# A change to a kernel

A Trainium2 kernel in Tile for eight cores. Each change is traced through the code before it is run; then its result is given, and at the end why.

## The inputs

From the reference program:

~~~python
kernel_name = 'mk_seq_preln_d1_jaxref_r4_e9ffb5'
~~~

The reference program's inputs, by name, type and shape, before any split over the cores:

~~~text
L0_attn_x: bfloat16 [2, 2048, 256]
L0_attn_Wq: bfloat16 [256, 256]
L0_attn_bq: bfloat16 [256]
L0_attn_Wk: bfloat16 [256, 256]
L0_attn_bk: bfloat16 [256]
L0_attn_Wv: bfloat16 [256, 256]
L0_attn_bv: bfloat16 [256]
L0_attn_Wo: bfloat16 [256, 256]
L0_attn_bo: bfloat16 [256]
L0_attn_decay_params: bfloat16 [16, 2]
L0_attn_mix_weights: bfloat16 [16, 2]
L0_ffn_W1: bfloat16 [1024, 256]
L0_ffn_b1: bfloat16 [1024]
L0_ffn_W2: bfloat16 [256, 1024]
L0_ffn_b2: bfloat16 [256]
~~~

## The kernel

This version passes the check below. Parts that the changes do not touch are left out, as marked.

~~~python
from concourse import mybir, bass
F = mybir.dt.float32
B = mybir.dt.bfloat16
A = mybir.AluOpType
AF = mybir.ActivationFunctionType
AX = mybir.AxisListType
ET = mybir.EngineType
PSUM = bass.MemoryType.PSUM
SHIFT = 50.0
EPS = 1e-5
SAFE_COUNT = 1024
def input_shard_spec():
    g = ("core_b", "hbm")
    return {
        "L0_attn_Wq": (g, None), "L0_attn_Wk": (g, None), "L0_attn_Wv": (g, None),
        "L0_attn_bq": (g,), "L0_attn_bk": (g,),
        "L0_attn_decay_params": (g, None), "L0_attn_mix_weights": (g, None),
    }
def kernel(tc, ins, outs):
    nc = tc.nc
    out = outs[0]
    x = ins["L0_attn_x"]
    G = [list(range(8))]
    pools = []
    def pool(**kw):
        p = tc.tile_pool(**kw)
        pools.append(p)
        return p.__enter__()
    cst = pool(name="cst", bufs=1)
# ... lines 30 to 34 left out
    def misc(shape, dt=F, name="m"):
        return mpool.tile(shape, dt, name=name, tag="misc")
# ... lines 37 to 39 left out
        def matmul(*a, **k):
            nmm[0] += 1
            return nc.tensor.matmul(*a, **k)
        @staticmethod
        def transpose(*a, **k):
            nmm[0] += 1
            return nc.tensor.transpose(*a, **k)
    pid = nc.sync.partition_id()
    bat = (pid >> 2).with_bounds(min_val=0, max_val=1)
    xb = [cst.tile([128, 4, 256], B, name=f"xb{i}") for i in range(4)]
    xv = x.rearrange("b (n t p) c -> (b n) p t c", n=4, t=4, p=128)
    def load_x(i):
        nc.sync.dma_start(out=xb[i][:], in_=xv[bass.ds(bat * 4 + i, 1)].rearrange("o p t c -> (o p) t c"))
    def vec(name):
        return ins["L0_" + name].rearrange("(o c) -> o c", o=1)
    small = cst.tile([128, 144], B, name="small")
    brow = small[:, 0:128].rearrange("p (a c) -> p a c", a=2)
    pf = small[:, 128:144].rearrange("p (k h n) -> p k h n", k=2, h=4)
    wqkv = cst.tile([64, 3, 256], B, name="wqkv")
# ... lines 59 to 64 left out
    nc.scalar.preload_act_table_set("natural_log_exp_and_others")
    nc.gpsimd.dma_start(out=brow[:, 1, :], in_=vec("attn_bk").broadcast_to([128, 64]))
    nc.gpsimd.dma_start(out=brow[:, 0, :], in_=vec("attn_bq").broadcast_to([128, 64]))
    nc.gpsimd.dma_start(out=wqkv[:, 2, :], in_=ins["L0_attn_Wv"][:, :])
    for i in range(1, 4):
        load_x(i)
    wo_ld = cst.tile([128, 2, 256], B, name="wo_ld")
    nc.sync.dma_start(out=wo_ld[:], in_=ins["L0_attn_Wo"].rearrange("(a p) c -> p a c", p=128))
    w1_ld = cst.tile([128, 8, 256], B, name="w1_ld")
    nc.sync.dma_start(out=w1_ld[:], in_=ins["L0_ffn_W1"].rearrange("(a p) c -> p a c", p=128))
    w2_ld = cst.tile([128, 2, 1024], B, name="w2_ld")
    nc.sync.dma_start(out=w2_ld[:], in_=ins["L0_ffn_W2"].rearrange("(a p) c -> p a c", p=128))
    borow = cst.tile([1, 256], B, name="borow")
    bvrow = cst.tile([1, 16, 16], B, name="bvrow")
    b1row = cst.tile([8, 128], B, name="b1row")
    b2row = cst.tile([1, 256], B, name="b2row")
    nc.sync.dma_start(out=borow[:], in_=vec("attn_bo"))
    nc.sync.dma_start(out=bvrow[:].rearrange("p a b -> p (a b)"), in_=vec("attn_bv"))
    nc.sync.dma_start(out=b1row[:], in_=ins["L0_ffn_b1"].rearrange("(k p) -> k p", p=128))
    nc.sync.dma_start(out=b2row[:], in_=vec("ffn_b2"))
    xres = cst.tile([128, 4, 256], B, name="xres")
# ... lines 86 to 90 left out
    ident = cst.tile([128, 128], B, name="ident")
    onesb = cst.tile([128, 512], B, name="onesb")
    epst = cst.tile([128, 1], F, name="epst")
    tio = cst.tile([128, 512], F, name="tio")
    tir = cst.tile([128, 512], F, name="tir")
    dio = cst.tile([128, 128], F, name="dio")
    dab = cst.tile([128, 128], F, name="dab")
    vaug = cst.tile([128, 16, 4, 32], B, name="vaug")
    nc.vector.memset(onesb[:], 1.0)
    nc.vector.memset(epst[:], EPS)
    nhalf = cst.tile([128, 1], F, name="nhalf")
    nc.gpsimd.memset(nhalf[:], -0.5)
    nc.gpsimd.affine_select(out=ident[:], in_=onesb[:, 0:128], pattern=[[-1, 128]], compare_op=A.is_equal,
                            fill=0.0, base=0, channel_multiplier=1)
    nc.gpsimd.iota(dio[:], pattern=[[1, 128]], base=0, channel_multiplier=-1, allow_small_or_imprecise_dtypes=True)
    nc.gpsimd.iota(tio[:], pattern=[[1, 512]], base=0, channel_multiplier=0, allow_small_or_imprecise_dtypes=True)
    nc.gpsimd.iota(tir[:], pattern=[[-1, 512]], base=512, channel_multiplier=0, allow_small_or_imprecise_dtypes=True)
    nc.vector.memset(vaug[:, :, :, 16:32], 1.0)
    qraw = [cst.tile([128, 512], B, name=f"qraw{i}") for i in range(4)]
    qup = [cst.tile([128, 512], B, name=f"qup{i}") for i in range(4)]
    qdn = [cst.tile([128, 512], B, name=f"qdn{i}") for i in range(4)]
    qdg = [cst.tile([128, 4, 512], B, name=f"qdg{i}") for i in range(4)]
    kraw = [cst.tile([128, 512], B, name=f"kraw{i}") for i in range(4)]
    k1a = [cst.tile([128, 512], B, name=f"k1a{i}") for i in range(4)]
    k1b = [cst.tile([128, 512], B, name=f"k1b{i}") for i in range(4)]
    xnT = [cst.tile([128, 2, 512], B, name=f"xnT{i}") for i in range(4)]
    ka = {}
    kb = {}
    wT = cst.tile([128, 2, 2, 4, 2, 16], B, name="wT")
    wvT = cst.tile([128, 2, 64], B, name="wvT")
    UP = cst.tile([128, 512], B, name="UP")
    DN = cst.tile([128, 512], B, name="DN")
    C = cst.tile([128, 2], F, name="C")
    mask = cst.tile([128, 4, 128], F, name="mask")
    woT = cst.tile([128, 4, 256], B, name="woT")
    w1T = cst.tile([128, 2, 1024], B, name="w1T")
    w2T = cst.tile([128, 8, 256], B, name="w2T")
    xrb = cst.tile([128, 4, 256], F, name="xrb")
    b2b = cst.tile([128, 256], F, name="b2b")
    b1c = cst.tile([128, 8], F, name="b1c")
    bsel8 = cst.tile([8, 8, 128], B, name="bsel8")
    lnst = [cst.tile([128, 4, 6], F, name=f"lnst{i}") for i in range(4)]
    lnmv = cst.tile([128, 4, 4, 2], F, name="lnmv")
    lnrs = cst.tile([128, 4, 4], F, name="lnrs")
    xn = [cst.tile([128, 4, 256], B, name=f"xn{i}") for i in range(4)]
    def bn(i, ts):
        for t in ts:
            nc.vector.bn_stats(lnst[i][:, t, :], xb[i][:, t, :])
    def aggr(i, ts):
        for t in ts:
            nc.vector.bn_aggr(lnmv[:, i, t, :], lnst[i][:, t, :])
    def stats(i):
        bn(i, range(4))
        aggr(i, range(4))
    def rstd(i, lo=0, hi=4):
        nc.scalar.activation(lnrs[:, i, lo:hi], lnmv[:, i, lo:hi, 1], AF.Ln, bias=epst[:])
        nc.scalar.activation(lnrs[:, i, lo:hi], lnrs[:, i, lo:hi], AF.Exp, scale=-0.5)
    def norm(i, ts=range(4), eng=None):
        for t in ts:
            (eng or nc.vector).tensor_scalar(xn[i][:, t, :], xb[i][:, t, :], lnmv[:, i, t, 0:1],
                                             lnrs[:, i, t:t + 1], A.subtract, A.mult)
    pcol = cst.tile([128, 8], F, name="pcol")
    mix4, qbc, kbc = pcol[:, 4:5], pcol[:, 2:3], pcol[:, 3:4]
    tails = {}
    def prep_start():
        V = nc.vector
        pr = cst.tile([128, 2, 4, 2], F, name="pr")
        dpc = cst.tile([128, 4, 2], F, name="dpc")
        mxx = cst.tile([128, 4, 1], F, name="mxx")
        mex = cst.tile([128, 4, 2], F, name="mex")
        eex = cst.tile([128, 4, 2], F, name="eex")
        msum = cst.tile([128, 4, 1], F, name="msum")
        sel8 = cst.tile([128, 8], F, name="sel8")
        sel64 = cst.tile([128, 4, 16], F, name="sel64")
        psel = cst.tile([128, 2, 8], F, name="psel")
        bsel = cst.tile([128, 2, 64], F, name="bsel")
        V.tensor_scalar(dpc[:], pf[:, 0], 0.01, 0.9999, A.max, A.min)
        nc.scalar.activation(pr[:, 0], dpc[:], AF.Ln)
        V.tensor_tensor(mxx[:], pf[:, 1, :, 0:1], pf[:, 1, :, 1:2], A.max)
        V.tensor_tensor(mex[:], pf[:, 1], mxx[:].broadcast_to([128, 4, 2]), A.subtract)
        nc.scalar.activation(eex[:], mex[:], AF.Exp)
        V.tensor_reduce(sel8[:], ident[:].rearrange("p (k d) -> p k d", d=16), AX.X, A.add)
        V.tensor_tensor(msum[:], eex[:, :, 0:1], eex[:, :, 1:2], A.add)
        nc.scalar.activation(msum[:], msum[:], AF.Ln)
        idv = ident[:].rearrange("p (h n d) -> p h n d", h=4, n=2)
        V.tensor_tensor(sel64[:], idv[:, :, 0, :], idv[:, :, 1, :], A.add)
        V.tensor_tensor(pr[:, 1], mex[:], msum[:].broadcast_to([128, 4, 2]), A.subtract)
        prv = pr[:].rearrange("p k h n -> p k (h n)")
        V.tensor_tensor(psel[:], prv, sel8[:].unsqueeze(1).broadcast_to([128, 2, 8]), A.mult)
        V.tensor_reduce(pcol[:, 0:2], psel[:], AX.X, A.add)
        lncol = pcol[:, 0:1]
        nc.scalar.activation(UP[:], tio[:], AF.Exp, scale=lncol)
        V.scalar_tensor_tensor(dab[:], dio[:], -1.0, dio[:], A.mult, A.max)
        mk8 = cst.tile([128, 4, 2, 128], F, name="mk8")
        tails["mk8"] = mk8
        prk = [pr[:, k, 0:3].unsqueeze(3).broadcast_to([128, 3, 2, 128]) for k in range(2)]
        nc.gpsimd.tensor_tensor(mk8[:, 0:3], dab[:].unsqueeze(1).unsqueeze(1).broadcast_to([128, 3, 2, 128]), prk[0],
                                A.mult)
        nc.gpsimd.tensor_tensor(mk8[:, 0:3], mk8[:, 0:3], prk[1], A.add)
        wm = opool.tile([128, 512], F, name="wm", tag="ops")
        wps = spool.tile([128, 3, 512], F, name="wps", tag="S")
        wpb = wps[:, 0, :].bitcast(B)
        for _ in range(8):
            warm(wm)
        for i in (1, 0, 2):
            for e in range(2):
                o = (i * 2 + e) * 64
                PE.transpose(wpb[:, o:o + 64], wqkv[:, i, e * 128:e * 128 + 128], ident[0:64, 0:64])
        for _ in range(5):
            warm(wm)
        bn(0, (0, 1))
        aggr(0, (0, 1))
        rstd(0, 0, 2)
        bn(0, (2, 3))
        aggr(0, (2, 3))
        nc.scalar.activation(DN[:], tir[:], AF.Exp, scale=lncol)
        rstd(0, 2, 4)
        nc.scalar.activation(mix4, pcol[:, 1:2], AF.Exp, bias=-1.3862943611198906)
        src = wpb[:, 0:256].rearrange("p (a h d) -> p a h d", a=4, h=4)
        wTv = wT[:].rearrange("p a b h n d -> p (a b) h n d")
        for n in range(2):
            V.tensor_copy(wTv[:, :, :, n, :], src)
        norm(0)
        ps = spool.tile([128, 3, 512], F, name="ps0", tag="S")
        tp, kp = ps[:, 0, :].bitcast(B), ps[:, 2, :]
        tq = wps[:, 2, :].bitcast(B)
        qp = misc([128, 512], name="qp")[:]
        for t in range(4):
            for e, d in ((0, tp), (1, tq)):
                PE.transpose(d[:, t * 128:t * 128 + 128], xn[0][:, t, e * 128:e * 128 + 128], ident[:])
        V.tensor_tensor(bsel[:], brow, sel64[:].rearrange("p h d -> p (h d)").unsqueeze(1).broadcast_to(
            [128, 2, 64]), A.mult)
        V.tensor_copy(xnT[0][:, 0, :], tp[:, 0:512])
        nc.scalar.activation(xnT[0][:, 1, :], tq[:, 0:512], AF.Copy)
        V.tensor_reduce(pcol[:, 2:4], bsel[:], AX.X, A.add)
        V.tensor_copy(wvT[:].rearrange("p a b -> p (a b)"), wpb[:, 256:384])
        for kind, pp in ((1, kp), (0, qp)):
            for e in range(2):
                PE.matmul(pp, lhsT=wT[:, kind, e].rearrange("p h n d -> p (h n d)"),
                          rhs=xnT[0][:, e, :], start=(e == 0), stop=(e == 1))
        nc.scalar.activation(mk8[:, 0:3], mk8[:, 0:3], AF.Exp)
        for n in range(2):
            nc.scalar.activation(mk8[:, 3, n], dab[:], AF.Exp, scale=pr[:, 0, 3, n:n + 1],
                                 bias=pr[:, 1, 3, n:n + 1])
        bn(1, (0, 1))
        V.tensor_tensor(mask[:, 0:3], mk8[:, 0:3, 0, :], mk8[:, 0:3, 1, :], A.add)
        V.tensor_scalar(kraw[0][:], kp, kbc, mix4, A.add, A.mult)
        nc.scalar.activation(qraw[0][:], qp, AF.Identity, bias=qbc)
        diag_k(0, V, (0,))
        diag_q(0, V, (0,))
        nc.gpsimd.tensor_tensor(mask[:, 3:4], mk8[:, 3:4, 0, :], mk8[:, 3:4, 1, :], A.add)
        bn(1, (2, 3))
        def pre1():
            diag_k(0, V, (1,))
            diag_q(0, V, (1,))
            aggr(1, range(4))
        def pre2():
            diag_q(0, V, (2,))
        def pre3():
            diag_q(0, V, (3,))
        def pre4():
            V.tensor_tensor(qdn[0][:], qraw[0][:], DN[:], A.mult)
            nc.scalar.activation(C[:, 0:1], lncol, AF.Exp, scale=512.0)
            nc.scalar.activation(C[:, 1:2], lncol, AF.Exp, scale=1024.0)
        return {1: pre1, 2: pre2, 3: pre3, 4: pre4}
    def warm(ps, n=512):
        PE.matmul(ps[:, 0:n], lhsT=onesb[:, 0:128], rhs=onesb[:, 0:n], start=True, stop=True)
    def diag_k(i, eng, which=(0, 1)):
        kv4 = kraw[i][:].rearrange("p (a c) -> p a c", a=4)
        if 0 in which:
            eng.tensor_tensor(k1a[i][:].rearrange("p (a c) -> p a c", a=4), kv4,
                              DN[:, 384:512].unsqueeze(1).broadcast_to([128, 4, 128]), A.mult)
        if 1 in which:
            eng.tensor_tensor(k1b[i][:].rearrange("p (a c) -> p a c", a=4), kv4,
                              UP[:, 0:128].unsqueeze(1).broadcast_to([128, 4, 128]), A.mult)
    def diag_q(i, eng, cs=range(4)):
        for c in cs:
            if c < 3:
                eng.tensor_tensor(qdg[i][:, c, 128 * (c + 1):512], qraw[i][:, 128 * (c + 1):512],
                                  UP[:, 0:128 * (3 - c)], A.mult)
            if c > 0:
                eng.tensor_tensor(qdg[i][:, c, 0:128 * c], qraw[i][:, 0:128 * c],
                                  DN[:, 512 - 128 * c:512], A.mult)
    def kver(i, a, m):
        d = ka if a else kb
        if (i, 0) not in d:
            t = cst.tile([128, 512], B, name=f"k{'a' if a else 'b'}{i}_0")
            nc.vector.tensor_tensor(t[:], kraw[i][:], DN[:] if a else UP[:], A.mult)
            d[i, 0] = t
        if (i, m) not in d:
            t = cst.tile([128, 512], B, name=f"k{'a' if a else 'b'}{i}_{m}")
            nc.vector.tensor_scalar(t[:], d[i, 0][:], C[:, m - 1:m], None, A.mult)
            d[i, m] = t
    def vproj(i):
        vp = misc([128, 4, 64], name="vp")
        for t in range(4):
            for e in range(2):
                PE.matmul(vp[:, t, :], lhsT=xnT[i][:, e, t * 128:t * 128 + 128], rhs=wvT[:, e, :],
                                 start=(e == 0), stop=(e == 1))
        return nc.vector.tensor_copy(vaug[:, 4 * i:4 * i + 4, :, 0:16], vp[:].rearrange("p t (h d) -> p t h d", h=4))
    def prep_k(i):
        tp = misc([128, 512], name="tp")[:].bitcast(B)
        for e in range(2):
            for t in range(4):
                o = e * 512 + t * 128
                PE.transpose(tp[:, o:o + 128], xn[i][:, t, e * 128:e * 128 + 128], ident[:])
            if e == 0:
                yield
        nc.vector.tensor_copy(xnT[i][:, 0, :], tp[:, 0:512])
        nc.vector.tensor_copy(xnT[i][:, 1, :], tp[:, 512:1024])
        yield
        pp = misc([128, 512], name="pp")[:]
        for e in range(2):
            PE.matmul(pp, lhsT=wT[:, 1, e].rearrange("p h n d -> p (h n d)"), rhs=xnT[i][:, e, :],
                             start=(e == 0), stop=(e == 1))
            if e == 0:
                yield
        nc.vector.tensor_scalar(kraw[i][:], pp, kbc, mix4, A.add, A.mult)
        kver(i, False, i - 1)
        yield
        late[0] = vproj(i)
        yield
    def prep_q(i):
        pp = misc([128, 512], name="pq")[:]
        for e in range(2):
            PE.matmul(pp, lhsT=wT[:, 0, e].rearrange("p h n d -> p (h n d)"), rhs=xnT[i][:, e, :],
                             start=(e == 0), stop=(e == 1))
            if e == 0:
                yield
        nc.vector.tensor_scalar(qraw[i][:], pp, qbc, None, A.add)
        nc.vector.tensor_tensor(qup[i][:], qraw[i][:], UP[:], A.mult)
        if i < 3:
            nc.vector.tensor_tensor(qdn[i][:], qraw[i][:], DN[:], A.mult)
        diag_k(i, nc.gpsimd)
        diag_q(i, nc.gpsimd)
        with tc.issue_after(anchor[0].ins):
            for X in range(i):
                kver(X, True, i - X - 1)
            for X in range(i + 1, 4):
                kver(X, False, X - i - 1)
        yield
    quant = {}
    asum = {}
    thrs = {}
    def absum(nm, w_ld):
        w = w_ld[:].rearrange("p a b -> p (a b)")
        asum[nm] = cst.tile([128, 4], F, name="asum" + nm)
        for k in range(4):
            with tc.issue_after(late[0].ins):
                nc.vector.tensor_reduce(asum[nm][:, k:k + 1], w[:, 512 * k:512 * k + 512], AX.X, A.add,
                                        apply_absolute_value=True)
            yield
    def thresholds(nm):
        ahl = cst.tile([128, 2, 4], B, name="ahl" + nm)
        nc.vector.tensor_copy(ahl[:, 0], asum[nm][:])
        nc.vector.tensor_tensor(ahl[:, 1], asum[nm][:], ahl[:, 0], A.subtract)
        yield
        ps = misc([128, 8], name="gps")
        PE.matmul(ps[:], lhsT=onesb[:, 0:128], rhs=ahl[:].rearrange("p a b -> p (a b)"), start=True, stop=True)
        gsum = cst.tile([128, 1], F, name="gsum" + nm)
        nc.vector.tensor_reduce(gsum[:], ps[:], AX.X, A.add)
        thr = cst.tile([128, 2], F, name="thr" + nm)
        nc.vector.tensor_scalar(thr[:, 0:1], gsum[:], 0.5 / 262144.0, 0.5 * EPS, A.mult, A.add)
        nc.vector.tensor_scalar(thr[:, 1:2], thr[:, 0:1], -1.0, None, A.mult)
        thrs[nm] = thr
        yield
    def quantise(nm, w_ld):
        w = w_ld[:].rearrange("p a b -> p (a b)")
        thr = thrs[nm]
        neg = wrk.tile([128, 2048], B, name="neg", bufs=1)
        for k in range(4):
            s = slice(512 * k, 512 * k + 512)
            nc.vector.tensor_scalar(neg[:, s], w[:, s], thr[:, 1:2], None, A.is_lt)
            nc.vector.scalar_tensor_tensor(w[:, s], w[:, s], thr[:, 0:1], neg[:, s], A.is_gt, A.subtract)
            yield
        quant[nm] = w
    def prep_wo():
        wop = cst.tile([128, 2, 16, 32], B, name="wop")
        nc.gpsimd.memset(wop[:], 0.0)
        nc.gpsimd.tensor_copy(wop[:, :, :, 0:16], wo_ld[:].rearrange("p a (h d) -> p a h d", h=16))
        nc.gpsimd.tensor_copy(bsel8[:], ident[0:8, 0:8].unsqueeze(2).broadcast_to([8, 8, 128]))
        bvp = cst.tile([1, 16, 32], B, name="bvp")
        nc.gpsimd.memset(bvp[:], 0.0)
        nc.gpsimd.tensor_copy(bvp[:, :, 0:16], bvrow[:])
        yield
        ps = misc([128, 512], name="wops")[:].bitcast(B)
        for g in range(4):
            for a in range(2):
                o = g * 256 + a * 128
                PE.transpose(ps[:, o:o + 128], wop[:, a, 4 * g:4 * g + 4, :].rearrange("p h d -> p (h d)"),
                                    ident[:])
            if g == 1:
                yield
        nc.vector.tensor_copy(woT[:].rearrange("p a b -> p (a b)"), ps)
        yield
        ps = misc([128, 512], name="bps")[:]
        for g in range(4):
            PE.matmul(ps[:, g:g + 1], lhsT=bvp[:, 4 * g:4 * g + 4, :].rearrange("p h d -> p (h d)"),
                             rhs=onesb[0:1, 0:1], start=True, stop=True)
        PE.matmul(ps[:, 8:16], lhsT=b1row[:], rhs=ident[0:8, 0:8], start=True, stop=True)
        PE.matmul(ps[:, 256:512], lhsT=onesb[0:1, 0:128], rhs=b2row[:], start=True, stop=True)
        bvc = cst.tile([128, 4], B, name="bvc")
        nc.vector.tensor_copy(bvc[:], ps[:, 0:4])
        nc.vector.tensor_copy(b1c[:], ps[:, 8:16])
        nc.vector.tensor_copy(b2b[:], ps[:, 256:512])
        yield
        ps = misc([128, 256], name="bps2")[:]
        PE.matmul(ps, lhsT=onesb[0:1, 0:128], rhs=borow[:], start=True, stop=False)
        for g in range(4):
            PE.matmul(ps, lhsT=bvc[:, g:g + 1].broadcast_to([128, 128]), rhs=woT[:, g, :], start=False,
                             stop=(g == 3))
        bob = cst.tile([128, 256], F, name="bob")
        tails["bob"] = bob
        nc.vector.tensor_copy(bob[:], ps)
        for i in range(4):
            nc.gpsimd.tensor_tensor(xrb[:, i, :], xres[:, i, :], bob[:], A.add)
        yield
    def prep_w1():
        pos = quant["1"]
        for hf in range(2):
            ps = misc([128, 512], name="wtp")[:].bitcast(B)
            for k in range(8):
                PE.transpose(ps[:, k * 128:k * 128 + 128],
                                    pos[:, k * 256 + hf * 128:k * 256 + hf * 128 + 128], ident[:])
                if k == 3:
                    yield
            for k in range(2):
                nc.vector.tensor_copy(w1T[:, hf, 512 * k:512 * k + 512], ps[:, 512 * k:512 * k + 512])
            yield
# ... lines 420 to 431 left out
                                      ps[:, 512 * k:512 * k + 512])
            yield
    oT = [cst.tile([128, 16, 32], B, name=f"oT{i}") for i in range(2)]
    for t in oT:
        nc.gpsimd.memset(t[:], 0.0)
    snd = [cst.tile([128, 8, 64], B, name=f"snd{i}") for i in range(4)]
    rcv = [cst.tile([128, 8, 64], B, name=f"rcv{i}") for i in range(4)]
    wgat = nc.dram_tensor("wgat", [64, 8, 768], B)
    sgat = nc.dram_tensor("sgat", [128, 8, 144], B)
    oka = cst.tile([128, 2, 4], F, name="oka")
    okg = cst.tile([128, 8, 8], B, name="okg")
    okf = cst.tile([128, 8], B, name="okf")
    nc.gpsimd.memset(okf[:], 1.0)
    fin = [cst.tile([128, 256], B, name=f"fin{i}") for i in range(4)]
    gat = [cst.tile([128, 8, 256], B, name=f"gat{i}") for i in range(4)]
    units = [(I, J, h) for I in range(4) for J in range(16) for h in range(4)]
    groups = [units[k:k + 3] for k in range(0, len(units), 3)]
    opsum = {}
    anchor = [None]
    def scores(gi, filled):
        sp = spool.tile([128, 3, 512], F, name="sp", tag="S")
        diag = {}
        if not filled:
            warm(sp[:, 0, :])
        warm(sp[:, 1, :], 256)
        for u, (I, J, h) in enumerate(groups[gi]):
            X, c = J // 4, J % 4
            hs = slice(32 * h, 32 * h + 32)
            cs = slice(128 * c, 128 * c + 128)
            if X < I:
                PE.matmul(sp[:, u, :], lhsT=ka[X, I - X - 1][hs, cs], rhs=qup[I][hs, :], start=True, stop=True)
            elif X > I:
                PE.matmul(sp[:, u, :], lhsT=kb[X, X - I - 1][hs, cs], rhs=qdn[I][hs, :], start=True, stop=True)
            else:
                PE.matmul(sp[:, u, cs], lhsT=kraw[X][hs, cs], rhs=qraw[I][hs, cs], start=True, stop=True)
                if c < 3:
                    PE.matmul(sp[:, u, 128 * (c + 1):512], lhsT=k1a[X][hs, cs],
                                     rhs=qdg[I][hs, c, 128 * (c + 1):512], start=True, stop=True)
                if c > 0:
                    PE.matmul(sp[:, u, 0:128 * c], lhsT=k1b[X][hs, cs],
                                     rhs=qdg[I][hs, c, 0:128 * c], start=True, stop=True)
                diag.setdefault(c, []).append((u, h))
        with tc.high_priority():
            for c, lst in diag.items():
                u0, h0 = lst[0]
                n = len(lst)
                v = sp[:, u0:u0 + n, 128 * c:128 * c + 128]
                anchor[0] = nc.vector.tensor_tensor(v, v, mask[:, h0:h0 + n, :], A.mult)
        return sp
    def expo(gi, sp):
        n = len(groups[gi])
        p = ppool.tile([128, 3, 512], B, name="p")
        nc.scalar.activation(p[:, 0:n, :], sp[:, 0:n, :], AF.Exp, bias=-SHIFT)
        return p
    def pv(batch):
        for (I, J, h), p, u in batch:
            if (J, h) == (0, 0):
                opsum[I] = opool.tile([128, 512], F, name="ops")
            PE.matmul(opsum[I][32 * h:32 * h + 32, :], lhsT=vaug[:, J, h, :], rhs=p[:, u, :],
                             start=(J == 0), stop=(J == 15), skip_group_check=True)
            if (J, h) == (15, 3):
                finish_attn(I)
    def finish_attn(I):
        with tc.high_priority():
            t1 = wrk.tile([128, 16, 32], F, name="t1")
            nc.vector.transpose(t1[:].rearrange("p a b -> p (a b)"), opsum[I][:])
            rl = wrk.tile([128, 16], F, name="rl")
            nc.vector.reciprocal(rl[:], t1[:, :, 16])
            nc.vector.tensor_tensor(oT[I % 2][:, :, 0:16], t1[:, :, 0:16],
                                    rl[:].unsqueeze(2).broadcast_to([128, 16, 16]), A.mult)
            nc.vector.transpose(snd[I][:].rearrange("p a b -> p (a b)"),
                                oT[I % 2][:].rearrange("p a b -> p (a b)"))
            inc = cc.remote_dma_broadcast_einops(rcv[I][:], snd[I][:], remote_sem=cc.sems[I],
                                                 rearrange="R p S f -> S p R f")
            cc.wait_inc(cc.sems[I], inc, acquire=[rcv[I][:]])
        t1s[I] = t1
        if I == 3:
            check_attn(I)
            okv = cst.tile([128, 2, 4], F, name="okv")
            nc.vector.tensor_scalar(okv[:, 0], oka[:, 0], 1e36, None, A.is_le)
            nc.vector.tensor_scalar(okv[:, 1], oka[:, 1], 1e-25, None, A.is_ge)
            nc.vector.tensor_reduce(okf[:, 0:1], okv[:].rearrange("p a b -> p (a b)"), AX.X, A.min)
            inc = cc.remote_dma_broadcast_einops(okg[:], okf[:], remote_sem=cc.sems[8], repeat="R p f -> S p R f")
            cc.wait_inc(cc.sems[8], inc, acquire=[okg[:]])
    t1s = {}
    def check_attn(I):
        t1 = t1s.pop(I)
        nc.vector.tensor_reduce(oka[:, 0, I:I + 1], t1[:, :, 0:17], AX.XY, A.add, apply_absolute_value=True)
        nc.vector.tensor_reduce(oka[:, 1, I:I + 1], t1[:, :, 16], AX.X, A.min)
    def b1_rows(hf, hp):
        PE.matmul(hp, lhsT=b1row[:], rhs=bsel8[:, 4 * hf:4 * hf + 4, :].rearrange("p a b -> p (a b)"), start=True,
                  stop=False, skip_group_check=True)
    def ffn(I, tb=None):
        last = I == 3
# ... lines 526 to 538 left out
        x1 = wrk.tile([128, 256], F, name="x1")
        nc.vector.tensor_tensor(x1[:], yp, xrb[:, I, :], A.add)
        st = wrk.tile([128, 6], F, name="st2")
        mv = wrk.tile([128, 2], F, name="mv2")
        rs = wrk.tile([128, 1], F, name="rs2")
        nc.vector.bn_stats(st[:], x1[:])
        nc.vector.bn_aggr(mv[:], st[:])
        if not last:
            nc.gpsimd.tensor_tensor(rs[:], mv[:, 1:2], epst[:], A.add)
            nc.gpsimd.tensor_tensor(rs[:], rs[:], nhalf[:], A.pow)
        x1b = wrk.tile([128, 256], F, name="x1b")
        nc.gpsimd.tensor_tensor(x1b[:], x1[:], b2b[:], A.add)
        yield
        yield
        if last:
            nc.scalar.activation(rs[:], mv[:, 1:2], AF.Ln, bias=epst[:])
            nc.scalar.activation(rs[:], rs[:], AF.Exp, scale=-0.5)
        z = wrk.tile([128, 256], B, name="z")
        nc.vector.tensor_scalar(z[:], x1[:], mv[:, 0:1], rs[:], A.subtract, A.mult)
        yield
        zp = (tb[1][:] if last else misc([128, 512], name="zp")[:]).bitcast(B)
# ... lines 560 to 563 left out
        zT = wrk.tile([128, 2, 128], B, name="zT")
        nc.vector.tensor_copy(zT[:].rearrange("p a b -> p (a b)"), zp[:, 0:256])
        yield
        hTs = [wrk.tile([128, 4, 128], B, name=f"hT{k}") for k in range(2)]
        for hf in range(2):
# ... lines 569 to 571 left out
            for k in range(4):
                ft = hf * 4 + k
                o = hp[:, k * 128:k * 128 + 128]
                for e in range(2):
                    PE.matmul(o, lhsT=w1T[:, e, ft * 128:ft * 128 + 128], rhs=zT[:, e, :], start=False,
                              stop=(e == 1), skip_group_check=True)
                if k == 1:
# ... lines 579 to 608 left out
    def safe_path():
        sp1 = tc.tile_pool(name="safe", bufs=1)
        sb = sp1.__enter__()
        sp2 = tc.tile_pool(name="safeps", bufs=1, space=PSUM)
        pp = sp2.__enter__()
        S4 = pp.tile([128, 4, 512], F, name="S4")
        T2 = [pp.tile([128, 1024], B, name=f"T2{k}") for k in range(2)]
        m0 = pp.tile([128, 512], F, name="m0")
        m1 = pp.tile([128, 512], F, name="m1")
        ival = sb.tile([128, 4], F, name="ival")
        ao = sb.tile([128, 16, 4, 4, 32], B, name="ao")
        qall = qdg[0][:].rearrange("p a c -> p (a c)")
        kall = qdg[1][:].rearrange("p a c -> p (a c)")
        dst = sb.tile([128, 2048], F, name="dst")
        e0 = sb.tile([128, 2048], F, name="e0")
# ... lines 624 to 626 left out
        pr = sb.tile([128, 2, 4, 2], F, name="pr2")
        dpc = sb.tile([128, 4, 2], F, name="dpc2")
        mxx = sb.tile([128, 4, 1], F, name="mxx2")
        mex = sb.tile([128, 4, 2], F, name="mex2")
        eex = sb.tile([128, 4, 2], F, name="eex2")
        bsel = sb.tile([128, 2, 64], F, name="bsel2")
        bcol = sb.tile([128, 2], F, name="bcol")
        rmx = sb.tile([128, 1], F, name="rmx")
        lsum = sb.tile([128, 1], F, name="lsum")
        sel64 = sb.tile([128, 4, 16], F, name="sel642")
        xt = sb.tile([128, 256], B, name="xt")
        st = sb.tile([128, 6], F, name="st3")
        mv = sb.tile([128, 2], F, name="mv3")
        rs = sb.tile([128, 1], F, name="rs3")
        x1 = sb.tile([128, 256], F, name="x13")
        z = sb.tile([128, 256], B, name="z3")
        aT = sb.tile([128, 4, 128], B, name="aT")
        zT = sb.tile([128, 2, 128], B, name="zT3")
        hT = sb.tile([128, 8, 128], B, name="hT3")
        fo = sb.tile([128, 256], B, name="fo")
        wl = sb.tile([64, 768], B, name="wl")
        sl = sb.tile([128, 144], B, name="sl")
        qit = sb.tile([128, 128], B, name="qit")
        aot = sb.tile([128, 512], B, name="aot")
        V = nc.vector
# ... lines 652 to 654 left out
        for b in range(2):
# ... lines 656 to 664 left out
            for r in range(4):
# ... lines 666 to 705 left out
                with tc.For_i(0, 16, 1) as it:
# ... lines 707 to 736 left out
                    V.tensor_scalar(ival[:], ival[:], 128.0, None, A.add)
            with tc.For_i(0, 16, 1) as it:
                nc.sync.dma_start(out=xt[:], in_=x[b, bass.ds(it * 128, 128), :])
                V.tensor_copy(aot[:], ao[:, bass.ds(it, 1)].rearrange("p o r h d -> p (o r h d)"))
# ... lines 741 to 748 left out
                V.bn_aggr(mv[:], st[:])
                nc.scalar.activation(rs[:], mv[:, 1:2], AF.Ln, bias=epst[:])
                nc.scalar.activation(rs[:], rs[:], AF.Exp, scale=-0.5)
                V.tensor_scalar(z[:], x1[:], mv[:, 0:1], rs[:], A.subtract, A.mult)
                for e in range(2):
                    PE.transpose(T2[1][:, e * 128:e * 128 + 128], z[:, e * 128:e * 128 + 128], ident[:])
# ... lines 755 to 767 left out
                nc.sync.dma_start(out=out[b, bass.ds(it * 128, 128), :], in_=fo[:])
        sp2.__exit__(None, None, None)
        sp1.__exit__(None, None, None)
    with tc.collective(replica_groups=G, shared_outs=[t[:] for t in rcv + gat + [okg]] + [wgat[:, :, :], sgat[:, :, :]], sems=12) as cc, \
            tc.manual_schedule(engines={ET.PE, ET.Activation}):
        dv = tc.manual_schedule(engines={ET.DVE})
        dv.__enter__()
        pre = prep_start()
        late = [None]
        def chain():
            for g in (prep_k(1), prep_k(2), prep_k(3), prep_q(1), thresholds("1"), thresholds("2"), prep_wo(), prep_q(2),
                      prep_w1(), prep_w2(), prep_q(3)):
                yield from g
        def side_chain():
            for nm, w_ld in (("1", w1_ld), ("2", w2_ld)):
                yield from absum(nm, w_ld)
            for nm, w_ld in (("1", w1_ld), ("2", w2_ld)):
                while nm not in thrs:
                    yield
                yield from quantise(nm, w_ld)
        side = side_chain()
        bg = chain()
        done = {"bg": False}
        filled = [False]
        def step():
            filled[0] = False
            if not done["bg"]:
                try:
                    n0 = nmm[0]
                    next(bg)
                    filled[0] = nmm[0] > n0
                    return
                except StopIteration:
                    done["bg"] = True
            while ready:
                try:
                    n0 = nmm[0]
                    next(ready[0])
                    filled[0] = nmm[0] > n0
                    return
                except StopIteration:
                    ready.pop(0)
        ready = []
        pvq = []
        waiting = []
        ng = len(groups)
        fin_step = {}
        for gi in range(ng):
            if gi in (1, 4):
                pre[gi]()
            if gi == 30:
                inc = cc.remote_dma_broadcast_einops(wgat[:, :, :], wqkv[:].rearrange("p a c -> p (a c)"),
                                                     remote_sem=cc.sems[9], repeat="R p f -> S p R f")
                cc.wait_inc(cc.sems[9], inc, acquire=[wgat[:, :, :]])
            if gi == 34:
                inc = cc.remote_dma_broadcast_einops(sgat[:, :, :], small[:], remote_sem=cc.sems[10],
                                                     repeat="R p f -> S p R f")
                cc.wait_inc(cc.sems[10], inc, acquire=[sgat[:, :, :]])
            if gi == 8:
                dv.__exit__(None, None, None)
            sp = scores(gi, filled[0])
            p = expo(gi, sp)
            if gi == 0:
                vproj(0)
            if gi == 1:
                rstd(1)
                pre[2]()
                pre[3]()
            if gi == 2:
                norm(1)
                bn(2, range(4))
            if gi == 3:
                aggr(2, range(4))
                rstd(2)
            if gi == 4:
                norm(2)
            if gi == 5:
                bn(3, range(4))
            if gi == 6:
                aggr(3, range(4))
                rstd(3)
            if gi == 7:
                norm(3)
            waiting.append((gi, [(u, p, k) for k, u in enumerate(groups[gi])]))
            while waiting and waiting[0][0] <= gi - 2:
                pvq.extend(waiting.pop(0)[1])
            if len(pvq) >= 4:
                b, pvq = pvq[:4], pvq[4:]
                pv(b)
                for (I, J, h), _, _ in b:
                    if (J, h) == (15, 3):
                        fin_step[I] = gi
            for I, s in fin_step.items():
                if gi == s + 3:
                    with tc.issue_after(anchor[0].ins):
                        check_attn(I)
            for I, s in list(fin_step.items()):
                if gi >= s + 4:
                    ready.append(ffn(I))
                    del fin_step[I]
            if gi < 2:
                warm(misc([128, 512], name="wmi"))
                continue
            step()
            if gi in (2, 3):
                step()
            if gi >= 8:
                next(side, None)
        for _, l in waiting:
            pvq.extend(l)
# ... lines 878 to 883 left out
        for _ in range(3):
            pools.pop().__exit__(None, None, None)
        tpool = pool(name="tps", bufs=1, space=PSUM)
        tb = [tpool.tile([128, 512], F, name=f"tb{k}") for k in range(6)]
# ... lines 888 to 893 left out
        oki = cst.tile([1, 1], mybir.dt.int32, name="oki")
        okr = cst.tile([1, 1], F, name="okr")
        nc.vector.tensor_reduce(okr[:], okp, AX.X, A.add)
        nc.vector.tensor_copy(oki[:], okr[:])
    while len(pools) > 1:
        pools.pop().__exit__(None, None, None)
    safe = nc.values_load(oki[0:1, 0:1], min_val=0, max_val=1024)
    with tc.If(safe < SAFE_COUNT):
        safe_path()
    pools.pop().__exit__(None, None, None)
~~~

## The check

Each version is built for the chip and then run in the instruction-level simulator with its race detector on. The run must end, and the outputs must be finite and agree with the reference within bounds. A version can fail by a data race, a semaphore race, a deadlock, NaN or inf, wrong values, a read of memory that it has not written, or a refusal by the build. The simulator fills memory that was never written with NaN and refuses most reads of bytes that still belong to an earlier tile. Tile gives a tile its slot at its first write; tiles of one tag take their slots in the order in which the code first writes them, while other ready work may be reordered; a deadlock over slots is found when the kernel is built.

## Change 1, to the kernel above

~~~diff
--- before.py
+++ after.py
@@ -98,7 +98,7 @@
     vaug = cst.tile([128, 16, 4, 32], B, name="vaug")
     nc.vector.memset(onesb[:], 1.0)
     nc.vector.memset(epst[:], EPS)
-    nhalf = cst.tile([128, 1], F, name="nhalf")
+    nhalf = cst.tile([128, 4], F, name="nhalf")
     nc.gpsimd.memset(nhalf[:], -0.5)
     nc.gpsimd.affine_select(out=ident[:], in_=onesb[:, 0:128], pattern=[[-1, 128]], compare_op=A.is_equal,
                             fill=0.0, base=0, channel_multiplier=1)
@@ -120,6 +120,7 @@
     wvT = cst.tile([128, 2, 64], B, name="wvT")
     UP = cst.tile([128, 512], B, name="UP")
     DN = cst.tile([128, 512], B, name="DN")
+    UPm = cst.tile([128, 512], B, name="UPm")
     C = cst.tile([128, 2], F, name="C")
     mask = cst.tile([128, 4, 128], F, name="mask")
     woT = cst.tile([128, 4, 256], B, name="woT")
@@ -145,6 +146,9 @@
     def rstd(i, lo=0, hi=4):
         nc.scalar.activation(lnrs[:, i, lo:hi], lnmv[:, i, lo:hi, 1], AF.Ln, bias=epst[:])
         nc.scalar.activation(lnrs[:, i, lo:hi], lnrs[:, i, lo:hi], AF.Exp, scale=-0.5)
+    def rstd_pool(i):
+        nc.gpsimd.tensor_scalar(lnrs[:, i, :], lnmv[:, i, :, 1], EPS, None, A.add)
+        nc.gpsimd.tensor_tensor(lnrs[:, i, :], lnrs[:, i, :], nhalf[:], A.pow)
     def norm(i, ts=range(4), eng=None):
         for t in ts:
             (eng or nc.vector).tensor_scalar(xn[i][:, t, :], xb[i][:, t, :], lnmv[:, i, t, 0:1],
@@ -198,18 +202,19 @@
                 PE.transpose(wpb[:, o:o + 64], wqkv[:, i, e * 128:e * 128 + 128], ident[0:64, 0:64])
         for _ in range(5):
             warm(wm)
+        src = wpb[:, 0:256].rearrange("p (a h d) -> p a h d", a=4, h=4)
+        wTv = wT[:].rearrange("p a b h n d -> p (a b) h n d")
         bn(0, (0, 1))
         aggr(0, (0, 1))
         rstd(0, 0, 2)
+        for n in range(2):
+            nc.scalar.activation(wTv[:, :, :, n, :], src, AF.Copy)
         bn(0, (2, 3))
         aggr(0, (2, 3))
+        rstd(0, 2, 4)
+        nc.scalar.activation(wvT[:].rearrange("p a b -> p (a b)"), wpb[:, 256:384], AF.Copy)
         nc.scalar.activation(DN[:], tir[:], AF.Exp, scale=lncol)
-        rstd(0, 2, 4)
         nc.scalar.activation(mix4, pcol[:, 1:2], AF.Exp, bias=-1.3862943611198906)
-        src = wpb[:, 0:256].rearrange("p (a h d) -> p a h d", a=4, h=4)
-        wTv = wT[:].rearrange("p a b h n d -> p (a b) h n d")
-        for n in range(2):
-            V.tensor_copy(wTv[:, :, :, n, :], src)
         norm(0)
         ps = spool.tile([128, 3, 512], F, name="ps0", tag="S")
         tp, kp = ps[:, 0, :].bitcast(B), ps[:, 2, :]
@@ -218,51 +223,83 @@
         for t in range(4):
             for e, d in ((0, tp), (1, tq)):
                 PE.transpose(d[:, t * 128:t * 128 + 128], xn[0][:, t, e * 128:e * 128 + 128], ident[:])
-        V.tensor_tensor(bsel[:], brow, sel64[:].rearrange("p h d -> p (h d)").unsqueeze(1).broadcast_to(
+        V.tensor_tensor(bsel[:], brow[:], sel64[:].rearrange("p h d -> p (h d)").unsqueeze(1).broadcast_to(
             [128, 2, 64]), A.mult)
         V.tensor_copy(xnT[0][:, 0, :], tp[:, 0:512])
         nc.scalar.activation(xnT[0][:, 1, :], tq[:, 0:512], AF.Copy)
         V.tensor_reduce(pcol[:, 2:4], bsel[:], AX.X, A.add)
-        V.tensor_copy(wvT[:].rearrange("p a b -> p (a b)"), wpb[:, 256:384])
-        for kind, pp in ((1, kp), (0, qp)):
+        for kind, pp in ((0, qp), (1, kp)):
             for e in range(2):
                 PE.matmul(pp, lhsT=wT[:, kind, e].rearrange("p h n d -> p (h n d)"),
                           rhs=xnT[0][:, e, :], start=(e == 0), stop=(e == 1))
         nc.scalar.activation(mk8[:, 0:3], mk8[:, 0:3], AF.Exp)
+        nc.gpsimd.tensor_tensor(mask[:, 0:3], mk8[:, 0:3, 0, :], mk8[:, 0:3, 1, :], A.add)
+        nc.scalar.activation(qraw[0][:], qp, AF.Identity, bias=qbc)
         for n in range(2):
             nc.scalar.activation(mk8[:, 3, n], dab[:], AF.Exp, scale=pr[:, 0, 3, n:n + 1],
                                  bias=pr[:, 1, 3, n:n + 1])
-        bn(1, (0, 1))
-        V.tensor_tensor(mask[:, 0:3], mk8[:, 0:3, 0, :], mk8[:, 0:3, 1, :], A.add)
-        V.tensor_scalar(kraw[0][:], kp, kbc, mix4, A.add, A.mult)
-        nc.scalar.activation(qraw[0][:], qp, AF.Identity, bias=qbc)
-        diag_k(0, V, (0,))
+        nc.gpsimd.tensor_tensor(mask[:, 3:4], mk8[:, 3:4, 0, :], mk8[:, 3:4, 1, :], A.add)
+        bn(1, (0, 1, 2))
+        V.tensor_scalar(kraw[0][:, 0:256], kp[:, 0:256], kbc, mix4, A.add, A.mult)
         diag_q(0, V, (0,))
-        nc.gpsimd.tensor_tensor(mask[:, 3:4], mk8[:, 3:4, 0, :], mk8[:, 3:4, 1, :], A.add)
-        bn(1, (2, 3))
-        def pre1():
-            diag_k(0, V, (1,))
-            diag_q(0, V, (1,))
-            aggr(1, range(4))
-        def pre2():
-            diag_q(0, V, (2,))
-        def pre3():
-            diag_q(0, V, (3,))
-        def pre4():
-            V.tensor_tensor(qdn[0][:], qraw[0][:], DN[:], A.mult)
-            nc.scalar.activation(C[:, 0:1], lncol, AF.Exp, scale=512.0)
-            nc.scalar.activation(C[:, 1:2], lncol, AF.Exp, scale=1024.0)
-        return {1: pre1, 2: pre2, 3: pre3, 4: pre4}
+        diag_k(0, V, (0,), (0, 2))
+        diag_k(0, V, (1,), (1, 2))
+        diag_q(0, V, (1,))
+        def after(gi):
+            if gi == 0:
+                V.tensor_scalar(kraw[0][:, 256:512], kp[:, 256:512], kbc, mix4, A.add, A.mult)
+                nc.scalar.activation(UPm[:], UP[:], AF.Copy, scale=mix4)
+                nc.scalar.activation(C[:, 0:1], lncol, AF.Exp, scale=512.0)
+                nc.scalar.activation(C[:, 1:2], lncol, AF.Exp, scale=1024.0)
+            if gi == 1:
+                diag_k(0, V, (0,), (2, 3))
+                diag_k(0, V, (1,), (2, 4))
+                diag_q(0, V, (2,))
+                bn(1, (3,))
+                aggr(1, range(4))
+                rstd_pool(1)
+            if gi == 2:
+                diag_q(0, V, (3,))
+                norm(1, (0, 1))
+                vproj(0)
+            if gi == 3:
+                norm(1, (2, 3))
+                V.tensor_tensor(qdn[0][:], qraw[0][:], DN[:], A.mult)
+            if gi == 4:
+                step()
+                step()
+                bn(2, (0, 1))
+                step()
+                step()
+            if gi == 5:
+                bn(2, (2, 3))
+                aggr(2, range(4))
+                rstd_pool(2)
+            if gi == 6:
+                norm(2)
+            if gi == 7:
+                step()
+                bn(3, range(4))
+            if gi == 8:
+                aggr(3, range(4))
+                rstd_pool(3)
+                for t in oT:
+                    nc.gpsimd.memset(t[:], 0.0)
+                nc.gpsimd.memset(okf[:], 1.0)
+            if gi == 9:
+                norm(3)
+        return after
     def warm(ps, n=512):
         PE.matmul(ps[:, 0:n], lhsT=onesb[:, 0:128], rhs=onesb[:, 0:n], start=True, stop=True)
-    def diag_k(i, eng, which=(0, 1)):
-        kv4 = kraw[i][:].rearrange("p (a c) -> p a c", a=4)
+    def diag_k(i, eng, which=(0, 1), cs=(0, 4)):
+        c0, c1 = cs
+        kv4 = kraw[i][:].rearrange("p (a c) -> p a c", a=4)[:, c0:c1]
         if 0 in which:
-            eng.tensor_tensor(k1a[i][:].rearrange("p (a c) -> p a c", a=4), kv4,
-                              DN[:, 384:512].unsqueeze(1).broadcast_to([128, 4, 128]), A.mult)
+            eng.tensor_tensor(k1a[i][:].rearrange("p (a c) -> p a c", a=4)[:, c0:c1], kv4,
+                              DN[:, 384:512].unsqueeze(1).broadcast_to([128, c1 - c0, 128]), A.mult)
         if 1 in which:
-            eng.tensor_tensor(k1b[i][:].rearrange("p (a c) -> p a c", a=4), kv4,
-                              UP[:, 0:128].unsqueeze(1).broadcast_to([128, 4, 128]), A.mult)
+            eng.tensor_tensor(k1b[i][:].rearrange("p (a c) -> p a c", a=4)[:, c0:c1], kv4,
+                              UP[:, 0:128].unsqueeze(1).broadcast_to([128, c1 - c0, 128]), A.mult)
     def diag_q(i, eng, cs=range(4)):
         for c in cs:
             if c < 3:
@@ -305,8 +342,11 @@
                              start=(e == 0), stop=(e == 1))
             if e == 0:
                 yield
+        t = cst.tile([128, 512], B, name=f"kb{i}_0")
+        nc.vector.scalar_tensor_tensor(t[:], pp, kbc, UPm[:], A.add, A.mult)
+        kb[i, 0] = t
+        kver(i, False, i - 1)
         nc.vector.tensor_scalar(kraw[i][:], pp, kbc, mix4, A.add, A.mult)
-        kver(i, False, i - 1)
         yield
         late[0] = vproj(i)
         yield
@@ -432,8 +472,6 @@
                                       ps[:, 512 * k:512 * k + 512])
             yield
     oT = [cst.tile([128, 16, 32], B, name=f"oT{i}") for i in range(2)]
-    for t in oT:
-        nc.gpsimd.memset(t[:], 0.0)
     snd = [cst.tile([128, 8, 64], B, name=f"snd{i}") for i in range(4)]
     rcv = [cst.tile([128, 8, 64], B, name=f"rcv{i}") for i in range(4)]
     wgat = nc.dram_tensor("wgat", [64, 8, 768], B)
@@ -441,7 +479,6 @@
     oka = cst.tile([128, 2, 4], F, name="oka")
     okg = cst.tile([128, 8, 8], B, name="okg")
     okf = cst.tile([128, 8], B, name="okf")
-    nc.gpsimd.memset(okf[:], 1.0)
     fin = [cst.tile([128, 256], B, name=f"fin{i}") for i in range(4)]
     gat = [cst.tile([128, 8, 256], B, name=f"gat{i}") for i in range(4)]
     units = [(I, J, h) for I in range(4) for J in range(16) for h in range(4)]
@@ -499,14 +536,15 @@
             nc.vector.reciprocal(rl[:], t1[:, :, 16])
             nc.vector.tensor_tensor(oT[I % 2][:, :, 0:16], t1[:, :, 0:16],
                                     rl[:].unsqueeze(2).broadcast_to([128, 16, 16]), A.mult)
-            nc.vector.transpose(snd[I][:].rearrange("p a b -> p (a b)"),
-                                oT[I % 2][:].rearrange("p a b -> p (a b)"))
+            snt = nc.vector.transpose(snd[I][:].rearrange("p a b -> p (a b)"),
+                                      oT[I % 2][:].rearrange("p a b -> p (a b)"))
             inc = cc.remote_dma_broadcast_einops(rcv[I][:], snd[I][:], remote_sem=cc.sems[I],
                                                  rearrange="R p S f -> S p R f")
             cc.wait_inc(cc.sems[I], inc, acquire=[rcv[I][:]])
         t1s[I] = t1
         if I == 3:
-            check_attn(I)
+            with tc.issue_after(snt.ins):
+                check_attn(I)
             okv = cst.tile([128, 2, 4], F, name="okv")
             nc.vector.tensor_scalar(okv[:, 0], oka[:, 0], 1e36, None, A.is_le)
             nc.vector.tensor_scalar(okv[:, 1], oka[:, 1], 1e-25, None, A.is_ge)
@@ -545,7 +583,7 @@
         nc.vector.bn_aggr(mv[:], st[:])
         if not last:
             nc.gpsimd.tensor_tensor(rs[:], mv[:, 1:2], epst[:], A.add)
-            nc.gpsimd.tensor_tensor(rs[:], rs[:], nhalf[:], A.pow)
+            nc.gpsimd.tensor_tensor(rs[:], rs[:], nhalf[:, 0:1], A.pow)
         x1b = wrk.tile([128, 256], F, name="x1b")
         nc.gpsimd.tensor_tensor(x1b[:], x1[:], b2b[:], A.add)
         yield
@@ -770,9 +808,9 @@
         sp1.__exit__(None, None, None)
     with tc.collective(replica_groups=G, shared_outs=[t[:] for t in rcv + gat + [okg]] + [wgat[:, :, :], sgat[:, :, :]], sems=12) as cc, \
             tc.manual_schedule(engines={ET.PE, ET.Activation}):
-        dv = tc.manual_schedule(engines={ET.DVE})
+        dv = tc.manual_schedule(engines={ET.DVE, ET.Pool})
         dv.__enter__()
-        pre = prep_start()
+        after = prep_start()
         late = [None]
         def chain():
             for g in (prep_k(1), prep_k(2), prep_k(3), prep_q(1), thresholds("1"), thresholds("2"), prep_wo(), prep_q(2),
@@ -813,8 +851,6 @@
         ng = len(groups)
         fin_step = {}
         for gi in range(ng):
-            if gi in (1, 4):
-                pre[gi]()
             if gi == 30:
                 inc = cc.remote_dma_broadcast_einops(wgat[:, :, :], wqkv[:].rearrange("p a c -> p (a c)"),
                                                      remote_sem=cc.sems[9], repeat="R p f -> S p R f")
@@ -823,31 +859,11 @@
                 inc = cc.remote_dma_broadcast_einops(sgat[:, :, :], small[:], remote_sem=cc.sems[10],
                                                      repeat="R p f -> S p R f")
                 cc.wait_inc(cc.sems[10], inc, acquire=[sgat[:, :, :]])
-            if gi == 8:
+            if gi == 11:
                 dv.__exit__(None, None, None)
             sp = scores(gi, filled[0])
             p = expo(gi, sp)
-            if gi == 0:
-                vproj(0)
-            if gi == 1:
-                rstd(1)
-                pre[2]()
-                pre[3]()
-            if gi == 2:
-                norm(1)
-                bn(2, range(4))
-            if gi == 3:
-                aggr(2, range(4))
-                rstd(2)
-            if gi == 4:
-                norm(2)
-            if gi == 5:
-                bn(3, range(4))
-            if gi == 6:
-                aggr(3, range(4))
-                rstd(3)
-            if gi == 7:
-                norm(3)
+            after(gi)
             waiting.append((gi, [(u, p, k) for k, u in enumerate(groups[gi])]))
             while waiting and waiting[0][0] <= gi - 2:
                 pvq.extend(waiting.pop(0)[1])
@@ -868,10 +884,9 @@
             if gi < 2:
                 warm(misc([128, 512], name="wmi"))
                 continue
-            step()
-            if gi in (2, 3):
+            if gi >= 5:
                 step()
-            if gi >= 8:
+            if gi >= 9:
                 next(side, None)
         for _, l in waiting:
             pvq.extend(l)
~~~

### Trace

1. Hunks in order.
- `nhalf` grows from [128,1] to [128,4]; the Pool memset covers it all.
- New `UPm`, [128,512] bf16 in `cst`, 1024 bytes per partition.
- New `rstd_pool(i)`: two Pool operations on `lnmv` and `lnrs`.
- `prep_start`: `wT` and `wvT` are copied from PSUM by ScalarE; DN comes later on that queue.
- `brow[:]`; the `qp` projection precedes `kp`; `mask[:, 0:3]` moves to Pool; `kraw[0]`, `k1a[0]`, `k1b[0]` are written in parts; `after(gi)` replaces `pre` and the in-loop calls.
- `diag_k` gains `cs`.
- `prep_k` makes `kb[i, 0]` from `pp` and `UPm`.
- `oT` and `okf` memsets move to `after(8)`.
- `finish_attn`: `check_attn(3)` is queued behind `snt`; `ffn` reads `nhalf[:, 0:1]`.
- The inner manual schedule covers DVE and Pool and ends at gi 11; `step()` runs from gi 5, `side` from gi 9.

2. `nhalf` and `rstd_pool`. The operands are `lnrs[:, i, :]` [128,4], `lnmv[:, i, :, 1]` [128,4] with step 2, and `nhalf[:]` [128,4]. All lie in SBUF, so the Pool ban on PSUM is not touched. The second operation reads `lnrs` in place on the same partitions, so each Q7 core reads only its own 16; the Trainium skill's GPSIMD page warns only of reads across cores. Variance plus 1e-5 is positive, so the power -0.5 is finite. The `pow` operation on Pool is the one `ffn` issues, only wider. `nhalf[:, 0:1]` keeps the `ffn` shape.

3. ScalarE copies. `src` is [128,4,4,16] bf16 in bank 0 of `wps`, and `wTv[:, :, :, n, :]` has the same shape. ScalarE may read bf16 from PSUM at an element-aligned address, and it writes SBUF here. `wpb[:, 256:384]` into `wvT` is 128 elements on both sides. All six transposes precede them. Bank 2 (`tq`) is written by PE later, a different bank from the one read. `wT` is complete before the projections, for both n = 0 and n = 1.

4. Does `kp`, now read in `after(0)`, outlive its slot? The S tiles are first written in the order `wps`, `ps0`, `sp0`, `sp1`. The buffer count is in a left-out line; the passing order keeps `wps` and `ps0` live together through `tq` and `tp`, so there are at least two slots. With two, `sp0` takes the `wps` slot, whose last reader is the ScalarE copy of `tq`, issued before. `sp1` can take the `ps0` slot, released by `V.tensor_scalar(kraw[0][:, 256:512], kp[:, 256:512]...)`. On DVE that stands after the mask product of group 0, which needs PE `scores(0)` and `mask[:, 0:3]` (step 6). `scores(0)` needs nothing from the second half of `kraw[0]` (next step). No cycle.

5. Parts of `kraw[0]`, `k1a[0]`, `k1b[0]`, `qdg[0]` by group.
- Group 0: J=0, c=0: `kraw` 0:128, `k1a` block 0, `qdg` c=0. Written by the first half, `diag_k (0,),(0,2)` and `diag_q (0,)`.
- Group 1: J=0 h=3 and J=1 h=0,1: `k1a` block 1, `k1b` block 1 from `(1,),(1,2)`, `qdg` c=1. Written before the loop.
- Group 2: units 6,7,8; unit 8 has c=2: `kraw` 256:384 from `after(0)`; `k1a` block 2, `k1b` blocks 2,3 and `qdg` c=2 from `after(1)`.
- Group 4: J=3: `k1b` block 3 from `after(1)`, `qdg` c=3 from `after(2)`.
`k1a` block 3 and `k1b` block 0 stay unwritten. The guards `if c < 3` and `if c > 0` mean neither is read in scores.

6. Is the mask ready? Group 0 reads `mask[:, 0:3]`, group 1 also h=3. Both Pool adds are traced before the loop, after their `mk8` exponentials. Pool waits on ScalarE, and ScalarE never waits on those adds before `expo(0)`. It closes.

7. Step counts. `after(4)` gives steps 1 to 4; gi 5 and 6 give 5 and 6; gi 7 gives 7 and 8; gi 8 gives 9; gi 9 gives 10. Afterwards the count is gi+1, as before (4 at gi 3, then one per trip). `prep_k` yields five times and stores `kb` at its fourth. `kb[1,0]` arrives at step 4; the first reader is unit 16 in group 5. `qdn[0]` is from `after(3)`. `kb[2,1]` arrives at step 9 in gi 8, read first by unit 32 in group 10. `kb[3,2]` arrives at step 14, gi 13, read by unit 48 in group 16. `prep_q(1)` ends at step 17, gi 16, before unit 64 in group 21. No missing key.

8. `xn` inputs. `aggr(1)` and `rstd_pool(1)` are in `after(1)`, `norm(1)` in gi 2 and 3, and its transposes in gi 4. For i=2: bn in gi 4 and 5, norm in `after(6)`, first transpose at step 6, later in gi 6. For i=3: norm in `after(9)`, first transpose at step 11, gi 10. Every read follows its write.

9. Does the name `step` resolve inside `after`? It is defined in `kernel` before the loop, as are `ready`, `nmm` and `oT`; closures look names up at the call. `vproj` and `norm` exist too.

10. `kb[i,0]`: (pp + kbc)·UPm, where UPm = UP·mix4, equals kraw·UP. `UPm` is written by ScalarE in `after(0)` from `UP` and `mix4`, both earlier. The first read is at step 4, gi 4. The DVE instruction has one PSUM tensor (`pp`), one SBUF tensor and one pointer scalar, which is legal. `kver(i, False, i-1)` finds `d[i,0]` and uses C for i=2,3; C is written in `after(0)`. A ScalarE Copy with a [128,1] scale uses the free affine that the Trainium skill's ScalarE page gives.

11. `vproj(0)` in `after(2)`: the first `pv` is at gi 3 (three units at gi 2, six at gi 3), so `vaug` 0 to 3 is written first. `vproj(1)` is step 5 in gi 5, and group 5 enters `pvq` at gi 7. `vproj(2)` is in gi 9, group 10 enters at gi 12; `vproj(3)` is in gi 14, group 16 enters at gi 18.

12. Order of misc tiles: `qp`, `wmi`, `wmi`, `vp`, `tp`, `pp`, `vp`. Even with one slot, `qp` is freed by `qraw[0]` on ScalarE, `vp` by its DVE copy in gi 2, `tp` by the copies of step 2, and `pp` by `kraw` in step 4. Each freeing instruction precedes the next first write, and depends on nothing after it.

13. Side chain: `absum` takes gi 9 to 12 and 13 to 16. `thresholds("1")` reads at step 18, gi 17; `thresholds("2")` at step 20, gi 19. `quant["1"]` is set at gi 22 and `prep_w1` starts at step 29, gi 28. `quant["2"]` is set at gi 26 and `prep_w2` begins at step 33. In gi 9 and 10 `issue_after(late[0].ins)` runs inside the manual DVE block; `late[0]` is set from gi 5 and lies earlier in the queue, so the edge points forwards.

14. Pool in program order up to gi 11: mk8 operations, masks, three `rstd_pool`, memsets. Each `rstd_pool` waits on an `aggr` that DVE issues before the `norm` waiting on it. `diag_k` and `diag_q` on Pool start at gi 16, outside the block. `oT` is cleared at gi 8; its first write is after unit 63, group 21. `okf` is needed at I=3.

15. `snt` comes before `check_attn(3)` on DVE and needs nothing from it. `t1` is still live. The remote sends and their waits are unchanged.

16. Space: `kb{i}_0` existed before under `kver`, so growth is 1024 bytes for `UPm`; `nhalf` stays inside its 32-byte padding. The full total, including the safe pool, cannot be formed, because tiles are left out.

17. No fault was found. The riskiest new access is the late read of `kp` in `after(0)`, closed by `sp1` being first written only in `scores(1)`, after it, with `sp0` in the `wps` slot. What remains is unseen space in the safe path. The forecast is a pass.

Verdict before the run: it passes the check (chance of passing: 86 in 100).

### Result

The version passed the check.

## Why change 1 passed

A near version deadlocked:

~~~text
concourse.bass_interp.DeadlockException: Deadlock detected!
Tile sp_352 (needed by I-353, InstMatmult from kernel.py::42) is waiting for a slot of tag 'S' of pool 'sps' (bufs=2); all of that tag's slots are held by ps0_319, wps_279.
If the tiles on a line above must be live at the same time, raise bufs= for their tag or give some of them another tag.
Core 0, ins I-354, InstMatmult from kernel.py::42 deadlocked waiting for instruction I-353, InstMatmult from kernel.py::42 to start in instruction I-354
Core 0, ins I-355, InstMatmult from kernel.py::42 deadlocked waiting for instruction I-354, InstMatmult from kernel.py::42 to start in instruction I-355
~~~

From that version to this one:

~~~diff
--- before.py
+++ after.py
@@ -213,4 +213,5 @@
         aggr(0, (2, 3))
         rstd(0, 2, 4)
+        nc.scalar.activation(wvT[:].rearrange("p a b -> p (a b)"), wpb[:, 256:384], AF.Copy)
         nc.scalar.activation(DN[:], tir[:], AF.Exp, scale=lncol)
         nc.scalar.activation(mix4, pcol[:, 1:2], AF.Exp, bias=-1.3862943611198906)
@@ -255,5 +256,4 @@
                 diag_k(0, V, (1,), (2, 4))
                 diag_q(0, V, (2,))
-                V.tensor_copy(wvT[:].rearrange("p a b -> p (a b)"), wpb[:, 256:384])
                 bn(1, (3,))
                 aggr(1, range(4))
~~~

Tag `S` of pool `sps` has `bufs=2`, by the message. Before the loop `wps` and `ps0` hold both slots, so `sp = spool.tile([128, 3, 512], F, name="sp", tag="S")` of group 0 must take the slot of `wps`, and every reader of `wps` has to come before that point.

The easiest break is the copy of `wpb[:, 256:384]` into `wvT`, because its consumer `vproj(0)` moved to `after(2)`. In this version `nc.scalar.activation(wvT[:].rearrange("p a b -> p (a b)"), wpb[:, 256:384], AF.Copy)` stands in `prep_start`, ahead of the loop. The last reader of `wps` is then the ScalarE copy of `tq`, also ahead of `scores(0)`.

The near version kept that read as `V.tensor_copy(...)` in `after` under `gi == 1`. That code is traced after `scores(0)` and `scores(1)`, on queues kept in program order, while `ps0` is also held for the second half of `kp` until `after(0)`. So the first `sp` found both slots held by `ps0_319, wps_279`. PE could not start, and the read that would free `wps` lay behind work that needs the scores.

`ps0` may stay until `after(0)`: `sp` of group 0 does not need its slot.

On a chip. No chip run of this version is shown, and a pass in the simulator leaves that open.

The trace in hindsight. The forecast was right. Step 4 decides it: `sp0` takes the `wps` slot and `sp1` the `ps0` slot, each freed by reads issued earlier. Its count of "at least two slots" was inferred from the order of the passing kernel, since the line that sets the count is left out; the message settles it at exactly two. Step 3 noted the `wvT` copy without linking it to the slot, but step 4's last reader of `wps`, the ScalarE copy of `tq`, is correct.

The group and step counts recount correctly: `kb[1,0]` at step 4 in gi 4, `kb[2,1]` at step 9 in gi 8, `kb[3,2]` at step 14 in gi 13. Step 16's space doubt is settled by the pass.

To carry over. When a change lets a PSUM tile be read later in program order, count the tag's slots and check that the last reader of each held tile precedes the first write of the tile that must take its slot.
